# A change to a kernel

A Trainium2 kernel in raw Bass. Each change is traced through the code before it is run; then its result is given, and at the end why.

## The inputs

From the reference program:

~~~python
kernel_name = 'mk_decoder_postln_d1_seqx_r4_331bc4'
~~~

The reference program's inputs, by name, type and shape:

~~~text
x: float32 [16, 112, 1024]
ctx_4096: float32 [16, 375, 1024]
L0_attn_Wqkv: float32 [1024, 768]
L0_attn_bqkv: float32 [768]
L0_attn_Wo: float32 [256, 1024]
L0_attn_bo: float32 [1024]
L0_xattn_Wq: float32 [1024, 1024]
L0_xattn_bq: float32 [1024]
L0_xattn_Wk: float32 [1024, 1024]
L0_xattn_bk: float32 [1024]
L0_ffn_gate_qweight: int32 [128, 2752]
L0_ffn_gate_scales: float32 [8, 2752]
L0_ffn_gate_qzeros: int32 [8, 344]
L0_ffn_gate_g_idx: int32 [1024]
L0_ffn_up_qweight: int32 [128, 2752]
L0_ffn_up_scales: float32 [8, 2752]
L0_ffn_up_qzeros: int32 [8, 344]
L0_ffn_up_g_idx: int32 [1024]
L0_ffn_down_qweight: int32 [344, 1024]
L0_ffn_down_scales: float32 [21, 1024]
L0_ffn_down_qzeros: int32 [21, 128]
L0_ffn_down_g_idx: int32 [2752]
~~~

## The kernel

This version passes the check below. Parts that the changes do not touch are left out, as marked.

~~~python
from contextlib import ExitStack
import numpy as np
import concourse.bass as bass
from concourse import mybir
F32 = mybir.dt.float32
F16 = mybir.dt.float16
BF16 = mybir.dt.bfloat16
I32 = mybir.dt.int32
U32 = mybir.dt.uint32
ALU = mybir.AluOpType
ACT = mybir.ActivationFunctionType
AX = mybir.AxisListType
RMAX = bass.bass_isa.ReduceOp.max
P = 128
EPS = 1e-5
PASSES = ((0, 0), (0, 1), (1, 0))
def decoder_layer(nc, t_in, out):
    x_d, ctx_d = t_in["x"], t_in["ctx_4096"]
    NB, S, D = x_d.shape
    CTX = ctx_d.shape[1]
    HD = t_in["L0_attn_Wo"].shape[0]
    FF = t_in["L0_ffn_gate_qweight"].shape[1]
    GU = t_in["L0_ffn_gate_scales"].shape[0]
    GD = t_in["L0_ffn_down_scales"].shape[0]
    KC = D // P
    HC = HD // P
    GB = 4
    NG = NB // GB
    TG = GB * S
    NT = NB * S
    NI = -(-FF // P)
    FP = NI * P
    LASTC = FF - (NI - 1) * P
    TT = NT // P
    HALF = 512
    CP = [min(P, CTX - c * P) for c in range(-(-CTX // P))]
    CC = len(CP)
    XS = 1024.0
    XF = 256.0
    NP = 4
    NF = NT // 2
    OPS = 7
# ... lines 43 to 49 left out
    h_d = nc.dram_tensor("h_scratch", (TT, P, NI, 2, P), F16).ap()
    tabr_d = nc.dram_tensor("table_scratch", (2, 4 * GU, FF), BF16).ap()
# ... lines 52 to 54 left out
    with ExitStack() as ctx:
        def sem(name):
            return ctx.enter_context(nc.semaphore(name))
        def sb(name, shape, dt):
            return ctx.enter_context(nc.sbuf_tensor(name, shape, dt))
        ARENA = 203 * 1024
        arena = sb("arena", [P, ARENA // 4], F32)
        def carve(byte, shape, dt):
            size = {F32: 4, I32: 4, U32: 4, F16: 2, BF16: 2}[dt]
            n = int(np.prod(shape)) * size
            assert byte % 4 == 0 and n % 4 == 0 and byte + n <= ARENA, (byte, n)
            v = arena[:, byte // 4:(byte + n) // 4]
            if dt is not F32:
                v = v.bitcast(dt)
            if len(shape) == 2:
                v = v.rearrange("p (a b) -> p a b", b=shape[1])
            elif len(shape) == 3:
                v = v.rearrange("p (a b c) -> p a b c", b=shape[1], c=shape[2])
            elif len(shape) == 4:
                v = v.rearrange("p (a b c d) -> p a b c d", b=shape[1], c=shape[2], d=shape[3])
            return v
# ... lines 76 to 79 left out
        at_xt = at_xs + 2 * D * 4
        at_yo = at_xt + KC * TG * 4
# ... lines 82 to 85 left out
        CTXP = CC * P
        at_pt3 = at_ctxt + KC * CTXP * 4
        at_ub = at_pt3 + CC * S * 4
        x2t = carve(at_x2t, [2, KC, NT], F16)
        wk = carve(at_x2t, [KC, D], F32)
        wq = [carve(at_x2t + KC * D * 4 + i * KC * P * 4, [KC, P], F32) for i in range(2)]
        sel = [carve(at_tab + m * 4 * P, [2, P], BF16) for m in range(2)]
        tabc = [carve(at_tab + 8 * P + s * 8 * P, [2, 2 * P], BF16) for s in range(2)]
# ... lines 94 to 152 left out
        assert at_xb + 2 * sum(NX) + 2 + 2 * FP <= at_tab
# ... lines 154 to 156 left out
        wgu = [None, None]
        wgu[0] = carve(at_f, [4 * OPS, 2, P], F16)
        at_f += OPS * 8 * P * 2
        wf32 = carve(at_f, [OPS * HALF], F32)
# ... lines 161 to 166 stand in the diff
        at_f += NT * 4
        wgu[1] = carve(at_f, [4 * OPS, 2, P], F16)
        at_spare = at_f + 8 * D
        at_f += OPS * 8 * P * 2
        wds = [carve(at_f + i * 4 * D, [2, D], F16) for i in range(2)]
        at_f += 8 * D
        h_f = carve(at_f, [TG], F32)
        g_a = [carve(at_f + (1 + i) * TG * 4, [TG], F32) for i in range(2)]
        g_b, g_c, g_d = [carve(at_f + (3 + i) * TG * 4, [TG], F32) for i in range(3)]
        g_act = g_a[0]
        up_c = wf32[:, D:D + TG]
# ... lines 178 to 183 left out
        NWT = 14
# ... lines 185 to 187 left out
        WD_GROUPS = ((0, 4), (4, 7), (7, 11), (11, NWT), (NWT, NWT + 3), (NWT + 3, NI - 2))
        def wd_in(lo, hi):
            if lo >= NWT:
                return wdb[:, lo - NWT:hi - NWT]
            k, first = lo // (NWT // 2), lo // (NWT // 2) * (NWT // 2)
# ... lines 193 to 211 left out
        inv_g, sc_u, inv_d, ghu = col("inv_g"), col("sc_u"), col("inv_d"), col("ghu")
        rowid, nib, four = col("rowid", 1), col("nib", 1), col("masks", KC)
# ... lines 214 to 226 left out
        psum = ctx.enter_context(nc.psum_tensor("psum", [P, 8 * 512], F32))
        bk = [psum[:, i * 512:(i + 1) * 512] for i in range(8)]
# ... lines 229 to 275 left out
        s_y3 = sem("sum3_ready"); s_hi = sem("x2_hi_ready"); s_lo = sem("x2_lo_ready")
        s_x2t = sem("x2T_in"); s_x2f = sem("x2_f32_permuted")
        s_qw = [sem(f"qw_in{i}") for i in range(2)]; s_tc = [sem(f"tabc_in{i}") for i in range(2)]
        s_qd = sem("qw_down_in")
        s_ga = sem("gather_in_psum"); s_wf = sem("weights_f32_ready"); s_dq = sem("dequant_step")
        s_z = sem("no_low_part"); s_wh = sem("weights_hi_ready"); s_wl = sem("weights_lo_ready")
        s_uo = sem("last_up_copied"); s_gp = sem("gate_in_psum"); s_up = sem("up_in_psum")
        s_si = sem("silu_ready"); s_hf = sem("h_f32_ready"); s_hh = sem("h_hi_ready"); s_hl = sem("h_lo_ready")
        s_ho = [sem(f"h_out{i}") for i in range(2)]
# ... lines 285 to 297 left out
        s_wds, WS0 = s_xs[2:4], 16 * NG
# ... lines 299 to 310 left out
        def is_last(i):
            return isinstance(i, int) and i == NI - 1
        def chunk_in(n, c):
            return (32 if c == CC - 1 else 16) * (n + 1)
        def known(n, limit):
            return isinstance(n, int) and n < limit
        def batches(g, has):
            for b in range(GB):
                n = g * GB + b
# ... lines 320 to 325 stand in the diff
        def pair(i, k):
            return [2 * i + k] if i < NP and k < 2 else []
        MIXED_ORDER = (2, 0, 3, 1)
        def half_of(p, i):
            t = MIXED_ORDER[p] if mixed(i) else p
            return t, t // 2, p < 2 if mixed(i) else p % 2 == 0
        T = {}
        @block.vector
        def _(dve):
            for i in range(2):
                dve.sem_inc(s_yout[i], 16)
                dve.sem_inc(s_x1o[i], 16)
                dve.sem_inc(s_ho[i], 32)
                dve.sem_inc(s_fin[i], 16)
            dve.sem_inc(s_hf, 2)
            dve.sem_inc(s_hl, 1)
            dve.sem_inc(s_hh, 1)
# ... lines 343 to 605 left out
            def context_max(n, c):
                dve.wait_ge(s_cx[c], chunk_in(n, c))
                ins = dve.tensor_reduce(cmx[0:CP[c], c:c + 1], cx[0:CP[c], c, :], AX.X, ALU.max,
# ... lines 609 to 616 left out
            def context_factor(n, b, undo=True):
                k = [1]
                def step(ins):
                    ins.then_inc(s_cf, 1)
# ... lines 621 to 629 left out
            def context_lo(n, b, c):
                dve.wait_ge(s_ch, CC * n + c + 1)
                dve.scalar_tensor_tensor(cxp[b % 2][0:CP[c], c, 1, :], cx[0:CP[c], c, :], fc[0:CP[c], b:b + 1],
                                         cxp[b % 2][0:CP[c], c, 0, :], ALU.mult, ALU.subtract).then_inc(s_cl, 1)
            def probs_lo(n):
                dve.wait_ge(s_ph, n + 1)
                for c in range(CC):
# ... lines 637 to 642 stand in the diff
                dve.reciprocal(rc3[0:S, b:b + 1], rs3[0:S, b:b + 1]).then_inc(s_rc3, 1)
# ... lines 644 to 648 left out
                if not known(n, 2):
                    dve.wait_ge(s_lo, n - 1)
                for h in range(2):
                    cols = slice(h * HALF, (h + 1) * HALF)
                    dve.wait_ge(s_at, 2 * n + h + 1)
                    dve.scalar_tensor_tensor(y[:, cols], bk[6 + h][0:S, :], rc3[0:S, b:b + 1],
                                             xr3[0:S, b % 2, cols], ALU.mult, ALU.add).then_inc(s_y3, 1)
# ... lines 656 to 661 left out
            def cross_attention(g, more):
                for b, n, has in batches(g, more):
# ... lines 664 to 668 left out
                    if has(1) and not known(n, 1):
# ... lines 670 to 674 left out
                    probs_lo(n)
# ... lines 676 to 682 stand in the diff
            k = [0]
            def factor_step(ins):
                ins.then_inc(s_fs, 1)
                k[0] += 1
                dve.wait_ge(s_fs, k[0])
            def largest_of_m(lo, hi, to):
                dve.wait_ge(s_me, 2 + hi)
                factor_step(dve.tensor_reduce(mgp[:, to:to + 1], m32[:, lo:hi, :].rearrange("p a b -> p (a b)"), AX.X,
# ... lines 691 to 723 left out
            for c in reversed(range(KC)):
                dve.wait_ge(s_mh, KC - c)
                dve.scalar_tensor_tensor(mp[:, c, 1, :], m32[:, c, :], fm, mp[:, c, 0, :], ALU.mult,
                                         ALU.subtract).then_inc(s_ml, 1)
            dve.wait_ge(s_ub, 1)
            dve.tensor_copy(u_b[0:S, :], psum[0:S, 2048:3072]).then_inc(s_ube, 1)
# ... lines 730 to 734 left out
            cross_attention(0, True)
# ... lines 736 to 772 stand in the diff
                count = CM0 + 3 * (j - NP)
                dve.wait_ge(s_wf, q)
                dve.wait_ge(s_cmb, count + 1)
                dve.tensor_tensor(s1, u1, u2, ALU.add).then_inc(s_cmb, 1)
                dve.tensor_tensor(u1, g1, u1, ALU.subtract)
                dve.wait_ge(s_cmb, count + 2)
# ... lines 779 to 806 stand in the diff
                    dve.scalar_tensor_tensor(xabp[i][0:S, 1, :], tsum[i][0:S, :], XF, xabp[i][0:S, 0, :],
# ... lines 808 to 814 stand in the diff
                for p in pair(i, 0):
                    sum_lo(p)
                hidden(i, 1)
                if more:
                    scaled(q + 1, 1, s_cmb if mixed(i + 1) else None)
                    masked(down_no(i), 2, s, i)
# ... lines 821 to 858 left out
            def mixed_chunk(i, s, e):
# ... lines 860 to 882 left out
                dequant(down_no(i), 2, s, i)
# ... lines 884 to 886 left out
                hidden_f32(i, 2, g_d, g_c)
                hidden_lo(i, 2)
                up_first(v, 1, bank)
# ... lines 890 to 897 stand in the diff
            with dve.Fori(NP // 2, NI // 2 - 1) as e:
# ... lines 899 to 902 left out
            with dve.Fori(0, TT // 2) as e:
                for s in range(2):
# ... lines 905 to 907 left out
                    for c in range(2):
                        cols = slice(c * HALF, (c + 1) * HALF)
# ... lines 910 to 915 left out
        def _(pool):
# ... lines 917 to 963 left out
            def m_chunk(e, i):
# ... lines 965 to 968 left out
                for k, w in enumerate((D // 2, D // 4, D // 8)):
                    pool.wait_ge(s_uc, 4 * m + k + 1)
                    to = part[:, 0:w] if w > P else acc_u[:, bass.ds(m * P, P)]
                    pool.tensor_tensor(to, part[:, 0:w], part[:, w:2 * w], ALU.add).then_inc(s_uc, 1)
                pool.wait_ge(s_uc, 4 * m + 4)
                pool.tensor_tensor(part, wk[:, bass.ds(m, 1), :].rearrange("p o d -> p (o d)"),
                                   bqc[:, bass.ds(m, 1)].to_broadcast([P, D]), ALU.mult).then_inc(s_pu, 1)
# ... lines 976 to 982 left out
            def g_lo(k, y, q):
                t = slice(q * 2 * S, (q + 1) * 2 * S)
                pool.wait_ge(s_ge, k + 1)
                pool.tensor_tensor(gtp[:, 1, y, t], g_f, gtp[:, 0, y, t], ALU.subtract).then_inc(s_gl, 1)
# ... lines 987 to 992 stand in the diff
                        inverse_std(NB + n - 1, S)
# ... lines 994 to 1003 stand in the diff
                g_lo(y, y, 0)
# ... lines 1005 to 1008 left out
            def low_part_of_last(q):
                pool.wait_ge(s_wl, q)
                pool.memset(wds[1][LASTC:P, 1, :], 0.0).then_inc(s_z, 1)
                pool.wait_ge(s_z, 1)
# ... lines 1013 to 1034 stand in the diff
                (one1, one2), (two1, two2) = [
                    [x[0:S, :].rearrange("p (q c) -> p q c", c=KC)[:, :, h * KC // 2:(h + 1) * KC // 2] for h in range(2)]
                    for x in xab]
                three, one, minus_four, two = [tsum[k][0:S, h * HALF:(h + 1) * HALF].rearrange("p (c q) -> p q c", q=P)
# ... lines 1039 to 1041 left out
                pool.tensor_tensor(three, two2, two1, ALU.subtract).then_inc(s_tb, 1)
                pool.tensor_tensor(one, two1, one1, ALU.subtract).then_inc(s_tb, 1)
# ... lines 1044 to 1046 left out
                pool.tensor_tensor(minus_four, one2, two, ALU.subtract).then_inc(s_tb, 1)
# ... lines 1048 to 1077 left out
        def _(act):
# ... lines 1079 to 1134 left out
            def g_out(k, y, q):
                act.wait_ge(s_g, k + 1)
                act.activation(gtp[:, 0, y, q * 2 * S:(q + 1) * 2 * S], bk[2 + y % 2][:, 0:2 * S], ACT.Identity,
                               scale=kg, bias=v2s[:, y:y + 1])
# ... lines 1139 to 1142 left out
            def context_hi(n, b, c):
                if c == 0:
                    act.wait_ge(s_cf, 4 * n + 4)
                act.activation(cxp[b % 2][0:CP[c], c, 0, :], cx[0:CP[c], c, :], ACT.Identity,
                               scale=fc[0:CP[c], b:b + 1]).then_inc(s_ch, 1)
            def x2_hi(n, b):
# ... lines 1149 to 1151 left out
                act.activation(x2f[0:S, :].rearrange("p (c q) -> p c q", c=KC),
                               yo[0:S, b % 2, :].rearrange("p (q c) -> p c q", c=KC), ACT.Identity,
                               scale=XF).then_inc(s_x2f, 1)
                if not known(n, 1):
                    act.wait_ge(s_x2t, 16 * n)
                act.wait_ge(s_x2f, n + 1)
                act.activation(x2p[0:S, 0, :], x2f[0:S, :], ACT.Identity).then_inc(s_hi, 1)
            def probs_hi(n):
                act.wait_ge(s_pt3, n + 1)
# ... lines 1161 to 1166 stand in the diff
                    act.activation(sp_[0:S, 0:CTX], sp_[0:S, 0:CTX], ACT.Exp, bias=nm3[0:S, :],
                                   accum_out=rs3[0:S, b:b + 1]).then_inc(s_ex3, 1)
                    if has(2):
                        g_out(KC + 4 * n + 1, 4 * (b % 2) + 1, 1 - b // 2)
                    probs_hi(n)
                    if has(2):
# ... lines 1173 to 1178 stand in the diff
                        for c in range(CC):
                            context_hi(n + 2, (b + 2) % GB, c)
# ... lines 1181 to 1193 left out
            act.activation(c0[0:S, :], bk[6][0:S, KC:KC + 1], ACT.Identity).then_inc(s_v2e, 1)
            act.wait_ge(s_fs, T["fm"])
            act.wait_ge(s_me, KC + 2)
            for c in reversed(range(KC)):
                if c < KC - 2:
                    act.wait_ge(s_ml, KC - 2 - c)
                act.activation(mp[:, c, 0, :], m32[:, c, :], ACT.Identity, scale=fm).then_inc(s_mh, 1)
            act.wait_ge(s_fs, T["g"])
            act.wait_ge(s_tabo, 16 * 12)
            act.wait_ge(s_selo, 16)
            for y in range(KC):
                g_out(y, y, 0)
                if y == 0:
                    act.wait_ge(s_t, T["sel"])
                if y < CC:
                    context_hi(1, 1, y)
            g_out(KC, 0, 1)
            cross_attention(0, True)
# ... lines 1212 to 1246 stand in the diff
                    if p:
                        act.wait_ge(s_tt[i], TT0 + 16 * p)
                    act.activation(xabp[i][0:S, 0, :], tsum[i][0:S, :], ACT.Identity, scale=XF).then_inc(s_th, 1)
            def high_sums(q, s):
                act.wait_ge(s_wf, q + 1)
                high_of_operands(s, 4, OPS)
# ... lines 1253 to 1259 stand in the diff
                    sum_hi(p)
                hidden(i, 1)
                if more and not mixed(i + 1):
                    high_part(q + 1, 1 - s, 1)
# ... lines 1264 to 1267 left out
                hidden(i, 2)
# ... lines 1269 to 1279 left out
            def mixed_chunk(i, s, e):
# ... lines 1281 to 1290 left out
                hidden_hi(i, 1)
# ... lines 1292 to 1295 left out
                high_part(down_no(i), s, 2, e)
                act.wait_ge(s_ad, AD0 + 7 * v + 5)
                silu(2, g_c)
                act.wait_ge(s_ad, AD0 + 7 * v + 6)
# ... lines 1300 to 1307 stand in the diff
            with act.Fori(NP // 2, NI // 2 - 1) as e:
                for s in range(2):
# ... lines 1310 to 1313 left out
        def _(pe):
            def transposed_rows(g, places):
                for k in places:
# ... lines 1317 to 1321 left out
                    for b in range(GB):
                        mm = pe.transpose(bk[xt_bank[k % 4]][:, b * S:(b + 1) * S], xs[0:S, b, KC - 1 - k::KC],
                                          ident[0:S, 0:S])
                    mm.then_inc(s_xt, 1)
            def product(out, pairs, last=None):
                for k, (a, r) in enumerate(pairs):
                    mm = pe.matmul(out, a, r, start=(k == 0), stop=(k == len(pairs) - 1))
                return mm
            pe.wait_ge(s_const, 4)
            def self_attention(g, more):
                pe.wait_ge(s_xl, KC * (g + 1))
                if known(g, 1):
                    for c in reversed(range(KC)):
                        pe.wait_ge(s_wpl, KC - c)
                        for f in range(2):
                            for w, a in PASSES:
                                mm = pe.matmul(bk[2 + f][:, 0:TG], wqp[:, c, w, f * P:(f + 1) * P], xtp[:, a, c, :],
# ... lines 1339 to 1429 left out
            for h in range(2):
                mm = pe.matmul(psum[0:S, 2048 + h * HALF:2048 + (h + 1) * HALF], ones[:].to_broadcast([P, S]),
# ... lines 1432 to 1440 left out
            def logits(n, b):
# ... lines 1442 to 1444 left out
                product(bk[5][0:S, 0:CTX], [(gtp[:, w, c, b * S:(b + 1) * S], cxt[b % 2][:, a, c, 0:CTX])
                                            for c in range(KC) for w, a in PASSES]).then_inc(s_l, 1)
            def probs_t(n):
# ... lines 1448 to 1450 left out
                for r in range(CC):
                    mm = pe.transpose(bk[4][0:CP[r], r * P:r * P + S], sp_[0:S, r * P:r * P + CP[r]],
                                      ident[0:S, 0:S])
                mm.then_inc(s_pt3, 1)
            def attended(n, b):
                pe.wait_ge(s_pl, n + 1)
                if known(n, 1):
                    pe.wait_ge(s_v2e, 1)
                    pe.wait_ge(s_cf, 4 + 1)
                else:
                    pe.wait_ge(s_y3, 2 * n)
# ... lines 1462 to 1477 stand in the diff
                    g_chunk(KC + 4 * n + 4)
            pe.wait_ge(s_me, KC + 2)
            pe.wait_ge(s_x1t[0], 32)
            for c in reversed(range(KC)):
                pe.wait_ge(s_ml, KC - c)
                for y in range(2):
                    for w, a in PASSES:
                        mm = pe.matmul(bk[2 + y][:, 0:2 * S], mp[:, c, w, y * P:(y + 1) * P], x1t[:, a, c, 0:2 * S],
                                       start=(c == KC - 1 and (w, a) == PASSES[0]),
                                       stop=(c == 0 and (w, a) == PASSES[-1]))
                    if c == 0:
                        mm.then_inc(s_g, 1)
            for k in range(2, KC + 1):
                g_chunk(k)
# ... lines 1492 to 1516 stand in the diff
            def gather_down(q, i):
                pe.wait_ge(s_sc, 16 * (i + 1))
                free_banks(q)
                for h in range(2):
                    for k, base in enumerate((2048, 3072)):
                        rows_ = slice(64 * k, 64 * k + 64)
                        mm = pe.matmul(psum[:, base + h * HALF:base + (h + 1) * HALF], selc[rows_, :],
# ... lines 1524 to 1542 stand in the diff
                        gather_gu(3 * i + 3, 1, 1 - s, e + s)
                    if t == (3 if joint else 2):
                        gather_down(down_no(i), i)
            WEIGHTS = dict(G1=0, G2=1, S3=2, U2=3, S1=4, S2=5, S4=6)
            def rows_operand(name, a, c, b):
                cols = slice(b * TG, (b + 1) * TG)
# ... lines 1549 to 1553 left out
            def seventh(out, s, weights, rows_, b):
                at = 4 * WEIGHTS[weights]
                product(out, [(wgu[s][:, at + c, w, :], rows_operand(rows_, a, c, b))
                              for c in range(KC // 2) for w, a in PASSES]).then_inc(s_pr, 1)
            def mixed_chunk(i, s, e):
                last = known(i, NI) and i == NI - 2
                for b in range(2):
# ... lines 1561 to 1569 left out
                    if b == 0:
# ... lines 1571 to 1574 left out
                        pe.wait_ge(s_wl, 3 * i + 1)
# ... lines 1576 to 1583 left out
                    if b == 0 and not last:
                        gather_gu(3 * i + 3, 1, 1 - s, e + s)
                    pe.wait_ge(s_cp, CP0 + v + 1)
                    seventh(bank[0], s, "S4", "X22", b)
                    pe.wait_ge(s_ad, AD0 + 7 * v + 1)
# ... lines 1589 to 1600 stand in the diff
            for i in range(2):
                pe.wait_ge(s_tt[i], TT0 + 4 * NB)
            with pe.Fori(NP // 2, NI // 2 - 1) as e:
# ... lines 1604 to 1611 left out
            def down_chunk(s, i, c):
                passes = PASSES if i < NI - 1 else ((0, 0), (1, 0))
                for w, a in passes:
                    mm = pe.matmul(bk[2 * s + c], ht[s][:, i, a, :], weights_of(i, w, c),
                                   start=(i == 0 and (w, a) == PASSES[0]), stop=(i == NI - 1 and (w, a) == passes[-1]))
                return mm
            def first_tile():
                pe.wait_ge(s_hf, 4 * NI + 1)
                for i in range(NI):
# ... lines 1621 to 1626 left out
                    for c in range(2):
                        if i == 0 and c == 1:
                            pe.wait_ge(s_hf, 4 * NI + 2)
                        mm = down_chunk(0, i, c)
# ... lines 1631 to 1649 left out
        def _(sp):
# ... lines 1651 to 1777 left out
            def load_x2t(n):
# ... lines 1779 to 1786 stand in the diff
                        if has(2):
                            load_ctx(n + 2, c)
                        if c == 0 and not known(n, 1):
                            store_x2(n - 1, (b + 1) % 2)
                    if has(1):
                        if not known(n, 1):
# ... lines 1793 to 1796 left out
                        for c in range(CC):
# ... lines 1798 to 1804 stand in the diff
                    if has(2):
                        sp.wait_ge(s_y3, 2 * (n + 1))
# ... lines 1807 to 1822 stand in the diff
            cross_attention(NG - 1, False)
            def load_down(i, w):
                rows8 = t_in["L0_ffn_down_qweight"][bass.ds(i * (P // 8), w // 8), :]
                for at in range(0, P, w):
                    sp.dma_start(wbuf_d.bitcast(I32)[at:at + w, :], rows8.unsqueeze(1).to_broadcast([w // 8, 8, D])
                                 ).then_inc(s_qd, 16)
                sp.dma_start(selc, seld_d[bass.ds(i, 1)].rearrange("o q c -> q (o c)")).then_inc(s_sc, 16)
            def load_first_tile():
                sp.wait_ge(s_ho[0], 32 * NI)
                sp.dma_start(ht[0][:, 0:NI - 1], h_d[0, :, 0:NI - 1]).then_inc(s_h0, 16)
            def store_wd(i, s):
                sp.dma_start(wd_d[bass.ds(i, 1)].rearrange("o p x -> p (o x)"),
                             wds[s].rearrange("p l d -> p (l d)")).then_inc(s_wds[s], 16)
            def load_wd(k):
                lo, hi = WD_GROUPS[k]
                sp.dma_start(wd_in(lo, hi).rearrange("p i l d -> p i (l d)"),
                             wd_d[lo:hi].rearrange("i p x -> p i x")).then_inc(s_wdl[k], 16)
# ... lines 1840 to 1852 left out
            def store_h(i, u):
                half = slice(u * TT // 2, (u + 1) * TT // 2)
                for l in range(2):
                    of = h_st[:, l, u * NT // 2:(u + 1) * NT // 2].rearrange("p (t c) -> p t c", c=P)
                    to = h_d[half, :, bass.ds(i, 1), l, :].rearrange("t p o c -> p t (o c)")
# ... lines 1858 to 1966 left out
    arrays, t_in = {}, {}
# ... lines 1968 to 1970 left out
        t_in[name] = nc.dram_tensor(f"in_{name}", a.shape, _mybir.dt.from_np(a.dtype), kind="ExternalInput").ap()
# ... lines 1972 to 1975 left out
~~~

## The check

Each version is built for the chip and then run in the instruction-level simulator with its race detector on. The run must end, and the outputs must be finite and agree with the reference within bounds. A version can fail by a data race, a semaphore race, a deadlock, NaN or inf, wrong values, a read of memory that it has not written, or a refusal by the build. The simulator fills memory that was never written with NaN and refuses most reads of bytes that still belong to an earlier tile.

## Change 1, to the kernel above

~~~diff
--- before.py
+++ after.py
@@ -161,6 +161,8 @@
         at_f += OPS * HALF * 4
         qw = [[carve(at_f + (s * 2 + m) * 4 * P, [P], U32) for m in range(2)] for s in range(2)]
         at_f += 16 * P
+        qw_first = [carve(at_xt + KC * CTXP * 4 + m * 4 * P, [P], U32) for m in range(2)]
+        assert at_xt + KC * CTXP * 4 + 8 * P <= at_yo
         wbuf_d = carve(at_f, [D], F32)
         at_f += 4 * D
         h_st = carve(at_f, [2, NT], F16)
@@ -320,6 +322,8 @@
                 yield b, n, (lambda k, b=b: has or b + k < GB)
         def mixed(i):
             return not isinstance(i, int) or NP <= i < NI - 1
+        def strips_of(q):
+            return psum[:, 0:2048] if known(q, 2) else psum[:, 2048:4096]
         def mixed_banks(s, b):
             return [bk[(2 * s + 3 * b + k) % 4][:, 0:TG] for k in range(4)]
         NPAIR = NB // 2
@@ -637,6 +641,60 @@
                     ins = dve.scalar_tensor_tensor(pt3[0:CP[c], 1, c, :], bk[4][0:CP[c], c * P:c * P + S], XS,
                                                    pt3[0:CP[c], 0, c, :], ALU.mult, ALU.subtract)
                 ins.then_inc(s_pl, 1)
+            def masked(q, kind, s, e):
+                if kind < 2:
+                    w = wf32[:, kind * D:(kind + 1) * D]
+                    dve.wait_ge(s_qw[s], 32 * (e + 1))
+                    if not isinstance(q, int) or q >= 2:
+                        dve.wait_ge(s_wh, q - 1)
+                        dve.wait_ge(s_wl, q - 1)
+                    words = qw_first if known(q, 2) else qw[s]
+                    dve.tensor_tensor(w.bitcast(U32).rearrange("p (j n) -> p j n", j=8),
+                                      words[kind].unsqueeze(1).to_broadcast([P, 8, P]),
+                                      four.bitcast(U32).unsqueeze(2).to_broadcast([P, 8, P]),
+                                      ALU.bitwise_and).then_inc(s_dq, 1)
+                else:
+                    w = wbuf_d
+                    dve.wait_ge(s_qd, 16 * (NI + 1) if is_last(e) else 16 * (e + 1))
+                    dve.tensor_scalar(w.bitcast(U32), w.bitcast(U32), nib.bitcast(U32), 15,
+                                      ALU.logical_shift_right, ALU.bitwise_and).then_inc(s_dq, 1)
+            def scaled(q, kind, done=None):
+                w = wbuf_d if kind == 2 else wf32[:, kind * D:(kind + 1) * D]
+                scales, zeros = psum[:, 2048:3072], psum[:, 3072:4096]
+                if kind < 2:
+                    w = w.rearrange("p (k r c) -> p r k c", k=2, r=4)
+                    strips = strips_of(q).rearrange("p (r k h c) -> p r k h c", r=4, k=2, h=2)
+                    scales, zeros = strips[:, :, :, 0, :], strips[:, :, :, 1, :]
+                dve.wait_ge(s_ga, q + 1)
+                dve.wait_ge(s_dq, 2 * q + 1)
+                dve.tensor_tensor(w, w.bitcast(U32), zeros, ALU.subtract).then_inc(s_dq, 1)
+                dve.wait_ge(s_dq, 2 * q + 2)
+                dve.tensor_tensor(w, w, scales, ALU.mult).then_inc(s_wf if done is None else done, 1)
+            def dequant(q, kind, s, e):
+                masked(q, kind, s, e)
+                scaled(q, kind)
+            def hidden_f32(i, p, up, gate):
+                n = LASTC if is_last(i) else P
+                dve.wait_ge(s_si, 4 * i + p + 1)
+                dve.wait_ge(s_hh, 4 * i + p + 1)
+                dve.wait_ge(s_hl, 4 * i + p + 1)
+                dve.scalar_tensor_tensor(h_f[0:n, :], up[0:n, :], sc_u[0:n, :], gate[0:n, :], ALU.mult,
+                                         ALU.mult).then_inc(s_hf, 1)
+            def hidden_lo(i, p):
+                n = LASTC if is_last(i) else P
+                t, u, first = half_of(p, i)
+                if first:
+                    dve.wait_ge(s_ho[u], 32 * (i + 1))
+                dve.wait_ge(s_hh, 4 * i + p + 2)
+                cols = slice(t * TG, (t + 1) * TG)
+                dve.tensor_tensor(h_st[0:n, 1, cols], h_f[0:n, :], h_st[0:n, 0, cols], ALU.subtract).then_inc(s_hl, 1)
+            def hidden(i, t):
+                if is_last(i):
+                    dve.wait_ge(s_uo, t + 1)
+                else:
+                    dve.wait_ge(s_up, 4 * i + t + 1)
+                hidden_f32(i, t, up_c if is_last(i) else bk[2 + t % 2][:, 0:TG], g_act)
+                hidden_lo(i, t)
             def add_attended(n, b):
                 y = yo[0:S, b % 2, :]
                 dve.wait_ge(s_ex3, n + 1)
@@ -676,7 +734,13 @@
                     if has(2):
                         context_max(n + 2, 1)
                         context_max(n + 2, 2)
+                    if known(n, NB) and n == NB - 2:
+                        dequant(0, 0, 0, 0)
+                    if known(n, NB) and n == NB - 1:
+                        hidden(0, 0)
                     add_attended(n, b)
+                    if known(n, NB) and n == NB - 2:
+                        dequant(1, 1, 0, 0)
                     if has(2):
                         context_largest(n + 2)
                         context_factor(n + 2, (b + 2) % GB)
@@ -736,37 +800,6 @@
             with dve.Fori(1, NG - 1) as g:
                 cross_attention(g, True)
             cross_attention(NG - 1, False)
-            def masked(q, kind, s, e):
-                if kind < 2:
-                    w = wf32[:, kind * D:(kind + 1) * D]
-                    dve.wait_ge(s_qw[s], 32 * (e + 1))
-                    if not isinstance(q, int) or q >= 2:
-                        dve.wait_ge(s_wh, q - 1)
-                        dve.wait_ge(s_wl, q - 1)
-                    dve.tensor_tensor(w.bitcast(U32).rearrange("p (j n) -> p j n", j=8),
-                                      qw[s][kind].unsqueeze(1).to_broadcast([P, 8, P]),
-                                      four.bitcast(U32).unsqueeze(2).to_broadcast([P, 8, P]),
-                                      ALU.bitwise_and).then_inc(s_dq, 1)
-                else:
-                    w = wbuf_d
-                    dve.wait_ge(s_qd, 16 * (NI + 1) if is_last(e) else 16 * (e + 1))
-                    dve.tensor_scalar(w.bitcast(U32), w.bitcast(U32), nib.bitcast(U32), 15,
-                                      ALU.logical_shift_right, ALU.bitwise_and).then_inc(s_dq, 1)
-            def scaled(q, kind, done=None):
-                w = wbuf_d if kind == 2 else wf32[:, kind * D:(kind + 1) * D]
-                scales, zeros = psum[:, 2048:3072], psum[:, 3072:4096]
-                if kind < 2:
-                    w = w.rearrange("p (k r c) -> p r k c", k=2, r=4)
-                    strips = psum[:, 2048:4096].rearrange("p (r k h c) -> p r k h c", r=4, k=2, h=2)
-                    scales, zeros = strips[:, :, :, 0, :], strips[:, :, :, 1, :]
-                dve.wait_ge(s_ga, q + 1)
-                dve.wait_ge(s_dq, 2 * q + 1)
-                dve.tensor_tensor(w, w.bitcast(U32), zeros, ALU.subtract).then_inc(s_dq, 1)
-                dve.wait_ge(s_dq, 2 * q + 2)
-                dve.tensor_tensor(w, w, scales, ALU.mult).then_inc(s_wf if done is None else done, 1)
-            def dequant(q, kind, s, e):
-                masked(q, kind, s, e)
-                scaled(q, kind)
             def weight_sums(q, j):
                 part = [wf32[:, k * HALF:(k + 1) * HALF] for k in range(OPS)]
                 g1, g2, u1, u2, s1, s2, s4 = part
@@ -779,28 +812,6 @@
                 dve.tensor_tensor(s2, s1, g1, ALU.subtract).then_inc(s_cmb, 1)
                 dve.wait_ge(s_cmb, count + 3)
                 dve.tensor_tensor(s4, g2, s2, ALU.subtract).then_inc(s_wf, 1)
-            def hidden_f32(i, p, up, gate):
-                n = LASTC if is_last(i) else P
-                dve.wait_ge(s_si, 4 * i + p + 1)
-                dve.wait_ge(s_hh, 4 * i + p + 1)
-                dve.wait_ge(s_hl, 4 * i + p + 1)
-                dve.scalar_tensor_tensor(h_f[0:n, :], up[0:n, :], sc_u[0:n, :], gate[0:n, :], ALU.mult,
-                                         ALU.mult).then_inc(s_hf, 1)
-            def hidden_lo(i, p):
-                n = LASTC if is_last(i) else P
-                t, u, first = half_of(p, i)
-                if first:
-                    dve.wait_ge(s_ho[u], 32 * (i + 1))
-                dve.wait_ge(s_hh, 4 * i + p + 2)
-                cols = slice(t * TG, (t + 1) * TG)
-                dve.tensor_tensor(h_st[0:n, 1, cols], h_f[0:n, :], h_st[0:n, 0, cols], ALU.subtract).then_inc(s_hl, 1)
-            def hidden(i, t):
-                if is_last(i):
-                    dve.wait_ge(s_uo, t + 1)
-                else:
-                    dve.wait_ge(s_up, 4 * i + t + 1)
-                hidden_f32(i, t, up_c if is_last(i) else bk[2 + t % 2][:, 0:TG], g_act)
-                hidden_lo(i, t)
             def sum_lo(p):
                 for i in (1, 0):
                     dve.wait_ge(s_th, TH0 + 2 * p + 2 - i)
@@ -808,7 +819,8 @@
                                              ALU.mult, ALU.subtract).then_inc(s_tl, 1)
             def chunk(i, s, e, more):
                 q = 3 * i + 2
-                hidden(i, 0)
+                if not known(i, 1):
+                    hidden(i, 0)
                 if more:
                     dequant(q, 0, 1 - s, e + s)
                     masked(q + 1, 1, 1 - s, e + s)
@@ -890,8 +902,6 @@
                 summed(v, 7)
                 hidden_f32(i, 3, g_b, g_a[1])
                 hidden_lo(i, 3)
-            dequant(0, 0, 0, 0)
-            dequant(1, 1, 0, 0)
             normalise(NB - 1, (NB - 1) % 2)
             for i in range(NP):
                 chunk(i, i % 2, i // 2, True)
@@ -987,6 +997,20 @@
             def x2_lo(n):
                 pool.wait_ge(s_hi, n + 1)
                 pool.tensor_tensor(x2p[0:S, 1, :], x2f[0:S, :], x2p[0:S, 0, :], ALU.subtract).then_inc(s_lo, 1)
+            def low_of_operands(s, lo, hi):
+                dst = wgu[s][:, lo * 4:hi * 4, :, :]
+                return pool.tensor_tensor(dst[:, :, 1, :], wf32[:, lo * HALF:hi * HALF].rearrange("p (c n) -> p c n", n=P),
+                                          dst[:, :, 0, :], ALU.subtract)
+            def low_part(q, s, kind, sums=False):
+                pool.wait_ge(s_wh, q + 1)
+                if kind == 2:
+                    ins = pool.tensor_tensor(wds[s][:, 1, :], wbuf_d, wds[s][:, 0, :], ALU.subtract)
+                elif sums:
+                    low_of_operands(s, 4, OPS)
+                    ins = low_of_operands(s, 2, 4)
+                else:
+                    ins = low_of_operands(s, 2 * kind, 2 * kind + 2)
+                ins.then_inc(s_wl, 1)
             def cross_attention(g, more):
                 for b, n, has in batches(g, more):
                     if not known(n, 1):
@@ -994,10 +1018,14 @@
                     if has(2):
                         for k in range(3):
                             g_lo(KC + 4 * n + k, 4 * (b % 2) + k, 1 - b // 2)
+                    if known(n, NB) and n == NB - 1:
+                        low_part(1, 0, 1)
                     if not known(n, 1):
                         x2_lo(n - 1)
                     if has(2):
                         g_lo(KC + 4 * n + 3, 4 * (b % 2) + 3, 1 - b // 2)
+                    if known(n, NB) and n == NB - 2:
+                        low_part(0, 0, 0)
             pool.wait_ge(s_mm, 2)
             pool.partition_all_reduce(magr, mag, P, RMAX).then_inc(s_mf, 1)
             for y in range(KC):
@@ -1013,22 +1041,6 @@
                 pool.wait_ge(s_wh, q + 1)
                 pool.tensor_tensor(wds[1][0:LASTC, 1, :], wbuf_d[0:LASTC, :], wds[1][0:LASTC, 0, :],
                                    ALU.subtract).then_inc(s_wl, 1)
-            def low_of_operands(s, lo, hi):
-                dst = wgu[s][:, lo * 4:hi * 4, :, :]
-                return pool.tensor_tensor(dst[:, :, 1, :], wf32[:, lo * HALF:hi * HALF].rearrange("p (c n) -> p c n", n=P),
-                                          dst[:, :, 0, :], ALU.subtract)
-            def low_part(q, s, kind, sums=False):
-                pool.wait_ge(s_wh, q + 1)
-                if kind == 2:
-                    ins = pool.tensor_tensor(wds[s][:, 1, :], wbuf_d, wds[s][:, 0, :], ALU.subtract)
-                elif sums:
-                    low_of_operands(s, 4, OPS)
-                    ins = low_of_operands(s, 2, 4)
-                else:
-                    ins = low_of_operands(s, 2 * kind, 2 * kind + 2)
-                ins.then_inc(s_wl, 1)
-            for m in range(2):
-                low_part(m, 0, m)
             inverse_std(2 * NB - 1, S)
             x2_lo(NB - 1)
             def row_sums(p):
@@ -1161,6 +1173,33 @@
                 for c in range(CC):
                     ins = act.activation(pt3[0:CP[c], 0, c, :], bk[4][0:CP[c], c * P:c * P + S], ACT.Identity, scale=XS)
                 ins.then_inc(s_ph, 1)
+            def high_of_operands(s, lo, hi):
+                return act.activation(wgu[s][:, lo * 4:hi * 4, 0, :],
+                                      wf32[:, lo * HALF:hi * HALF].rearrange("p (c n) -> p c n", n=P), ACT.Identity)
+            def high_part(q, s, kind, stored=None):
+                act.wait_ge(s_wf, q + 1)
+                if kind == 2:
+                    if stored is not None:
+                        act.wait_ge(s_wds[s], WS0 + 16 * stored)
+                    act.activation(wds[s][:, 0, :], wbuf_d, ACT.Identity).then_inc(s_wh, 1)
+                else:
+                    high_of_operands(s, 2 * kind, 2 * kind + 2).then_inc(s_wh, 1)
+            def hidden_hi(i, p):
+                n = LASTC if is_last(i) else P
+                t, u, first = half_of(p, i)
+                if first:
+                    act.wait_ge(s_ho[u], 32 * (i + 1))
+                act.wait_ge(s_hf, 4 * i + p + 3)
+                act.activation(h_st[0:n, 0, t * TG:(t + 1) * TG], h_f[0:n, :], ACT.Identity).then_inc(s_hh, 1)
+            def hidden(i, t):
+                joint = is_last(i)
+                n = LASTC if joint else P
+                act.wait_ge(s_gp, 4 * (i if i < NP else NP) + t + 1)
+                act.wait_ge(s_hf, 4 * i + t + 2)
+                act.activation(g_act[0:n, :], bk[t % 2][0:n, 0:TG], ACT.Silu, scale=inv_g[0:n, :]).then_inc(s_si, 1)
+                if joint:
+                    act.activation(up_c[0:n, :], bk[t % 2][P - n:P, 0:TG], ACT.Identity).then_inc(s_uo, 1)
+                hidden_hi(i, t)
             def cross_attention(g, more):
                 for b, n, has in batches(g, more):
                     act.wait_ge(s_lm, n + 1)
@@ -1173,6 +1212,11 @@
                         g_out(KC + 4 * n + 2, 4 * (b % 2) + 2, 1 - b // 2)
                     if not known(n, 1):
                         x2_hi(n - 1, b + 1)
+                    if known(n, NB) and n == NB - 2:
+                        for m in range(2):
+                            high_part(m, 0, m)
+                    if known(n, NB) and n == NB - 1:
+                        hidden(0, 0)
                     if has(2):
                         g_out(KC + 4 * n + 3, 4 * (b % 2) + 3, 1 - b // 2)
                         act.wait_ge(s_at, 2 * n + 2)
@@ -1212,35 +1256,8 @@
             with act.Fori(1, NG - 1) as g:
                 cross_attention(g, True)
             cross_attention(NG - 1, False)
-            def high_of_operands(s, lo, hi):
-                return act.activation(wgu[s][:, lo * 4:hi * 4, 0, :],
-                                      wf32[:, lo * HALF:hi * HALF].rearrange("p (c n) -> p c n", n=P), ACT.Identity)
-            def high_part(q, s, kind, stored=None):
-                act.wait_ge(s_wf, q + 1)
-                if kind == 2:
-                    if stored is not None:
-                        act.wait_ge(s_wds[s], WS0 + 16 * stored)
-                    act.activation(wds[s][:, 0, :], wbuf_d, ACT.Identity).then_inc(s_wh, 1)
-                else:
-                    high_of_operands(s, 2 * kind, 2 * kind + 2).then_inc(s_wh, 1)
             def silu(p, gate, n=P):
                 act.activation(gate[0:n, :], gate[0:n, :], ACT.Silu, scale=inv_g[0:n, :]).then_inc(s_si, 1)
-            def hidden_hi(i, p):
-                n = LASTC if is_last(i) else P
-                t, u, first = half_of(p, i)
-                if first:
-                    act.wait_ge(s_ho[u], 32 * (i + 1))
-                act.wait_ge(s_hf, 4 * i + p + 3)
-                act.activation(h_st[0:n, 0, t * TG:(t + 1) * TG], h_f[0:n, :], ACT.Identity).then_inc(s_hh, 1)
-            def hidden(i, t):
-                joint = is_last(i)
-                n = LASTC if joint else P
-                act.wait_ge(s_gp, 4 * (i if i < NP else NP) + t + 1)
-                act.wait_ge(s_hf, 4 * i + t + 2)
-                act.activation(g_act[0:n, :], bk[t % 2][0:n, 0:TG], ACT.Silu, scale=inv_g[0:n, :]).then_inc(s_si, 1)
-                if joint:
-                    act.activation(up_c[0:n, :], bk[t % 2][P - n:P, 0:TG], ACT.Identity).then_inc(s_uo, 1)
-                hidden_hi(i, t)
             def sum_hi(p):
                 for i in (1, 0):
                     act.wait_ge(s_tb, TB0 + 4 * p + 4 - 2 * i)
@@ -1253,7 +1270,8 @@
                 high_of_operands(s, 2, 4).then_inc(s_wh, 1)
             def chunk(i, s, more):
                 q = 3 * i + 2
-                hidden(i, 0)
+                if not known(i, 1):
+                    hidden(i, 0)
                 if more:
                     high_part(q, 1 - s, 0)
                 for p in pair(i, 0):
@@ -1300,8 +1318,6 @@
                 silu(3, g_a[1])
                 hidden_hi(i, 2)
                 hidden_hi(i, 3)
-            for m in range(2):
-                high_part(m, 0, m)
             x2_hi(NB - 1, 1)
             for i in range(NP):
                 chunk(i, i % 2, True)
@@ -1462,16 +1478,55 @@
                 for h in range(2):
                     product(bk[6 + h][0:S, :], [(pt3[0:CP[r], w, r, :], cxp[b % 2][0:CP[r], r, a, h * HALF:(h + 1) * HALF])
                                                 for r in range(CC) for w, a in PASSES]).then_inc(s_at, 1)
+            def free_banks(q):
+                if not isinstance(q, int) or q > 0:
+                    pe.wait_ge(s_wf, q)
+            def gather_strips(q, pieces):
+                free_banks(q)
+                for j in range(8):
+                    r, k = j % 4, j // 4
+                    rows_ = slice(32 * r, 32 * r + 32)
+                    out = strips_of(q)[:, 512 * r + 256 * k:512 * r + 256 * k + 256]
+                    for m, table, lo, hi in pieces:
+                        to, of = out, table[rows_, m, :]
+                        if hi - lo < P:
+                            to = out.rearrange("p (h c) -> p h c", h=2)[:, :, lo:hi]
+                            of = of.rearrange("p (h c) -> p h c", h=2)[:, :, 0:hi - lo]
+                        mm = pe.matmul(to, sel[m][rows_, k, :], of, start=True, stop=True)
+                mm.then_inc(s_ga, 1)
+            def gather_gu(q, m, s, e):
+                pe.wait_ge(s_tc[s], 128 * (e + 1))
+                gather_strips(q, [(m, tabc[s], 0, P)])
+            def chunk_product(i, s, t, m, done):
+                cols = slice(t * TG, (t + 1) * TG)
+                if t == 0:
+                    pe.wait_ge(s_wl, max(3 * i, 1) + m)
+                product(bk[2 * m + t % 2][:, 0:TG],
+                        [(wgu[s][:, m * KC + c, w, :], x2t[:, a, c, cols])
+                         for c in range(KC) for w, a in PASSES]).then_inc(done, 1)
             def cross_attention(n):
                 b = n % GB
                 logits(n, b)
+                if n == NB - 1:
+                    pe.wait_ge(s_x2t, 16 * (NB - GB))
+                    free_banks(2)
+                    chunk_product(0, 0, 0, 0, s_gp)
                 if n + 2 < NB:
                     g_chunk(KC + 4 * n + 1)
                     g_chunk(KC + 4 * n + 2)
                 probs_t(n)
                 if n + 2 < NB:
                     g_chunk(KC + 4 * n + 3)
+                if n == NB - 2:
+                    pe.wait_ge(s_t, T["sel"])
+                    pe.wait_ge(s_re, NB)
+                    pe.wait_ge(s_ge, KC * NB // 2)
+                    gather_gu(0, 0, 0, 0)
+                if n == NB - 1:
+                    chunk_product(0, 0, 0, 1, s_up)
                 attended(n, b)
+                if n == NB - 2:
+                    gather_gu(1, 1, 0, 0)
                 if n + 2 < NB:
                     largest_of_context(n + 2)
                 if n + 3 < NB:
@@ -1492,25 +1547,6 @@
             pe.wait_ge(s_ube, 1)
             for n in range(NB):
                 cross_attention(n)
-            def free_banks(q):
-                if not isinstance(q, int) or q > 0:
-                    pe.wait_ge(s_wf, q)
-            def gather_strips(q, pieces):
-                free_banks(q)
-                for j in range(8):
-                    r, k = j % 4, j // 4
-                    rows_ = slice(32 * r, 32 * r + 32)
-                    out = psum[:, 2048 + 512 * r + 256 * k:2048 + 512 * r + 256 * k + 256]
-                    for m, table, lo, hi in pieces:
-                        to, of = out, table[rows_, m, :]
-                        if hi - lo < P:
-                            to = out.rearrange("p (h c) -> p h c", h=2)[:, :, lo:hi]
-                            of = of.rearrange("p (h c) -> p h c", h=2)[:, :, 0:hi - lo]
-                        mm = pe.matmul(to, sel[m][rows_, k, :], of, start=True, stop=True)
-                mm.then_inc(s_ga, 1)
-            def gather_gu(q, m, s, e):
-                pe.wait_ge(s_tc[s], 128 * (e + 1))
-                gather_strips(q, [(m, tabc[s], 0, P)])
             def gather_last(q, s, e):
                 pe.wait_ge(s_tc[s], 128 * (e + 1))
                 gather_strips(q, [(m, tabc[s], m * LASTC, (m + 1) * LASTC) for m in range(2)])
@@ -1524,19 +1560,17 @@
                                        tab_d[rows_, h * HALF:(h + 1) * HALF], start=True, stop=True)
                 mm.then_inc(s_ga, 1)
             def chunk(i, s, e, more):
-                pe.wait_ge(s_wl, max(3 * i, 1))
                 joint = is_last(i)
-                for t in range(4):
-                    cols = slice(t * TG, (t + 1) * TG)
+                for t in range(1 if known(i, 1) else 0, 4):
                     if t == 3:
                         pe.wait_ge(s_x2t, 16 * NB)
                     pe.wait_ge(s_hf, 4 * i + t + 1)
-                    for m, done in ((0, s_gp), (1, s_up))[:1 if joint else 2]:
-                        if t == 0 and m == 1:
-                            pe.wait_ge(s_wl, max(3 * i, 1) + 1)
-                        product(bk[2 * m + t % 2][:, 0:TG],
-                                [(wgu[s][:, m * KC + c, w, :], x2t[:, a, c, cols])
-                                 for c in range(KC) for w, a in PASSES]).then_inc(done, 1)
+                    chunk_product(i, s, t, 0, s_gp)
+                    if i == 0 and t == 1:
+                        pe.wait_ge(s_y3, 2 * NB)
+                        gather_gu(2, 0, 1, 1)
+                    if not joint:
+                        chunk_product(i, s, t, 1, s_up)
                     if t == 0 and more:
                         gather_gu(3 * i + 2, 0, 1 - s, e + s)
                     if t == 1 and more:
@@ -1589,12 +1623,7 @@
                     seventh(bank[1], s, "G2", "X21", b)
                     pe.wait_ge(s_ad, AD0 + 7 * v + 4)
                     seventh(bank[2], s, "U2", "T4", b)
-            pe.wait_ge(s_y3, 2 * NB)
-            pe.wait_ge(s_t, T["sel"])
             pe.wait_ge(s_tin[2], 32)
-            gather_gu(0, 0, 0, 0)
-            gather_gu(1, 1, 0, 0)
-            pe.wait_ge(s_x2t, 16 * (NB - GB))
             for i in range(NP):
                 chunk(i, i % 2, i // 2, True)
             pe.wait_ge(s_hf, 4 * NP + 2)
@@ -1779,8 +1808,22 @@
                 sp.wait_ge(s_lo, n + 1)
                 sp.dma_start_transpose(x2t.rearrange("p l k t -> p (l k) t")[:, :, bass.ds(n * S, S)],
                                        x2p[0:S, :, :].rearrange("p l d -> p (l d)")).then_inc(s_x2t, 16)
+            def load_chunk(i, s, w):
+                for m, name in enumerate(("gate", "up")):
+                    to = qw[s][m][:, 0:w] if w == P else qw[s][0][:, m * w:(m + 1) * w]
+                    if known(i, 1):
+                        to = qw_first[m]
+                    sp.dma_start(to, t_in[f"L0_ffn_{name}_qweight"][:, bass.ds(i * P, w)].bitcast(
+                        U32)).then_inc(s_qw[s], 16)
+                for r in range(4):
+                    for lo, hi in ((0, 3 * GU), (3 * GU, 4 * GU)):
+                        at = 0 if lo == 0 else P
+                        sp.dma_start(tabc[s][32 * r + lo:32 * r + hi, :, at:at + w],
+                                     tabr_d[:, lo:hi, bass.ds(i * P, w)].rearrange("m g c -> g m c")).then_inc(s_tc[s], 16)
             def cross_attention(g, more):
                 for b, n, has in batches(g, more):
+                    if known(n, NB) and n == NB - 2:
+                        load_chunk(0, 0, P)
                     for c in range(CC):
                         if has(1):
                             sp.wait_ge(s_cl, CC * (n + 1) + c + 1)
@@ -1798,7 +1841,6 @@
                             load_cxt(c, (b + 1) % 2)
                     if not has(1):
                         sp.wait_ge(s_l, NB)
-                        load_chunk(0, 0, P)
                         load_chunk(1, 1, P)
                     if not known(n, 1):
                         load_x2t(n - 1)
@@ -1807,16 +1849,6 @@
                         load_residual(n + 2, (b + 2) % GB)
                     if known(n, 3):
                         load_x1t(5 + n)
-            def load_chunk(i, s, w):
-                for m, name in enumerate(("gate", "up")):
-                    to = qw[s][m][:, 0:w] if w == P else qw[s][0][:, m * w:(m + 1) * w]
-                    sp.dma_start(to, t_in[f"L0_ffn_{name}_qweight"][:, bass.ds(i * P, w)].bitcast(
-                        U32)).then_inc(s_qw[s], 16)
-                for r in range(4):
-                    for lo, hi in ((0, 3 * GU), (3 * GU, 4 * GU)):
-                        at = 0 if lo == 0 else P
-                        sp.dma_start(tabc[s][32 * r + lo:32 * r + hi, :, at:at + w],
-                                     tabr_d[:, lo:hi, bass.ds(i * P, w)].rearrange("m g c -> g m c")).then_inc(s_tc[s], 16)
             cross_attention(0, True)
             with sp.Fori(1, NG - 1) as g:
                 cross_attention(g, True)
~~~

### Trace

1. The hunks, in order.
 - Allocation: `qw_first`, two [P] U32 words at `at_xt + KC*CTXP*4`, with an assert.
 - `strips_of(q)`: banks 0-3 for q = 0, 1; banks 4-7 otherwise.
 - DVE: `masked`, `scaled`, `dequant`, `hidden*` move up. `dequant(0)`, `dequant(1)` go into n = NB-2 and `hidden(0,0)` into n = NB-1; `chunk(0)` drops its `hidden(0,0)`.
 - Pool: `low_part(0)` goes to n = NB-2, `low_part(1)` to n = NB-1.
 - ACT: both `high_part` calls go to n = NB-2, `hidden(0,0)` to n = NB-1.
 - PE: gathers 0 and 1 go to n = NB-2, the t = 0 products to n = NB-1; `chunk(0)` starts at t = 1 with a new call `gather_gu(2, 0, 1, 1)`. The block before the chunk loop loses its `s_y3`, `s_t` and `s_x2t` waits.
 - SP: `load_chunk(0, 0, P)` moves to the start of n = NB-2.

2. `qw_first`: are its bytes written under that name before the read? SP's `if known(i, 1): to = qw_first[m]` writes both words, +16 each on `s_qw[0]`. `masked(0,0,0,0)` waits `s_qw[s], 32 * (e + 1)` = 32, which both loads must complete. `masked(1,1,0,0)` picks `qw_first` again because q = 1 < 2. The assert bounds it below `at_yo`. Other tenants of that range sit in lines left out. The names and counts agree.

3. Table rows for chunk 0: 4 × 2 DMAs of 16 give `s_tc[0]` = 128, and gathers 0 and 1 wait 128*(0+1). The table scratch is read earlier than before; SP has already waited on `s_cl` in preceding trips, and those follow `context_hi`, which ACT issues after `act.wait_ge(s_tabo, 16 * 12)`. Ordered.

4. Do banks 0-3 collide in gather 0? The `g_out` reads use `bk[2 + y % 2]`. The g chunks number KC + 4(NB-2); with KC = 8 that is 4NB, equal to `KC * NB // 2`, which PE waits on `s_ge`. No g chunk is issued at n = NB-2. `s_re` at NB covers another access whose lines are left out. The Trainium skill on PSUM says that two engines meeting in one bank and quadrant raise an error, so gather 1 over the same banks matters: `free_banks(1)` waits `s_wf` ≥ 1, which DVE's last read of strips 0 increments. Gate product 0 into bank 0 waits `free_banks(2)`, `s_wf` ≥ 2. Attention keeps banks 4, 5, 6, 7. Closed.

5. Can the n = NB-2 trip stall? PE: `probs_t`, gather 0, `attended`, gather 1. DVE: `probs_lo`, `dequant(0)` (`s_ga` 1, `s_dq` 1 then 2, `s_wf` 1), `add_attended`, `dequant(1)` (`s_ga` 2, `s_dq` 3 then 4, `s_wf` 2). `attended` needs `s_pl`, incremented before `dequant(0)`; gather 1 needs `s_wf` 1, incremented before `add_attended`. ACT's `high_part(0)`, `high_part(1)` need `s_wf` 1 and 2, and Pool's `low_part(0)` needs `s_wh` 1. No cycle.

6. The n = NB-1 trip: PE's gate product waits `s_wl` ≥ max(0,1)+0 = 1, from Pool's previous trip. After `probs_t`, the up product waits `s_wl` ≥ 2; Pool's `low_part(1)` needs `s_wh` 2. `s_x2t` at 16*(NB-4) is a clean wait because `x2_hi` waits for transpose n-1 before `x2p` is rewritten. ACT `hidden(0,0)`: `s_gp` 1, `s_hf` 2 (preset), then `s_si` 1; `hidden_hi` waits `s_hf` 3, given by DVE `hidden_f32`, which waits `s_si` 1, `s_hh` 1, `s_hl` 1. `hidden_lo` waits `s_hh` 2. PE's `attended(NB-1)` depends on none of this beyond the products, and DVE's `add_attended` follows. The trip completes.

7. Relocated waits in PE `chunk`: the old opening `s_wl` wait of max(3i,1) is now in `chunk_product` at t = 0, m = 0, and the m = 1 wait is the same value plus one. For i = 0 both were taken at n = NB-1. Closed.

8. `chunk(0, 0, 0, True)` on PE: the t = 0 branch `gather_gu(3 * i + 2, 0, 1 - s, e + s)` no longer runs for i = 0. For that trip it was `gather_gu(2, 0, 1, 0)`, since e + s = 0 + 0. The replacement is `gather_gu(2, 0, 1, 1)`. Its wait is `pe.wait_ge(s_tc[s], 128 * (e + 1))`, so `s_tc[1]` ≥ 256. Is 256 available by then?

9. The printed increments of `s_tc[s]` are all in `load_chunk`: 8 × 16 = 128 per call. `load_chunk(1, 1, P)` at n = NB-1 takes `s_tc[1]` to 128. The next call with s = 1 would be chunk 3's, which overwrites `tabc[1]` and `qw[1]`. Those must hold chunk 1 until gathers 2 and 3 and DVE's masks 2 and 3 have used them. Gather 2 is the very instruction held back.

10. Does the index convention permit another reading? DVE in `chunk(0)` calls `dequant(q, 0, 1 - s, e + s)` = `dequant(2, 0, 1, 0)`, waiting `s_qw[1]` at 32, one load. PE's later `gather_gu(3 * i + 3, 1, 1 - s, e + s)` in the same chunk waits `s_tc[1]` at 128 for the same table. For i = 1 the call is `gather_gu(5, 0, 0, 1)`, where e = 1 does mean the second load of slot 0. So 256 means the second load of slot 1, chunk 3.

11. Following the stall: PE stops before gather 2 and `s_ga` stays at 2. DVE's `scaled(2, ...)` waits `s_ga` ≥ 3. ACT's `high_part(2)` waits `s_wf` ≥ 3. PE's up product for t = 1 sits behind the stall, so `s_up` stays at 1 and `hidden(0, 1)` stops as well. SP's lines that issue chunk 3's load are left out; any ordering that protects `tabc[1]` waits on PE's progress, and an unordered load would have been a race in the passing code.

12. Weighing: the bank sharing, `qw_first` and early hidden step close by printed waits, apart from arena aliasing in lines left out. The wait for 256 on `s_tc[1]`, with 128 obtainable, is met on every schedule. The forecast is a hang in the first feed-forward chunk, PE waiting for table rows whose load depends on PE going on.

Verdict before the run: it deadlocks (chance of passing: 5 in 100).

### Result

The version deadlocked.

~~~text
DeadlockException: Deadlock detected!
simulate(): machine quiescent with 9 timeline(s) still parked — deadlock:
  Core 0: DVE waits for PE, PE waits for SP, SP waits for DVE.
  The program has branches, so an instruction said to be still to come may never run.
  Core 0: DVE is stuck at I-1848 (EventSemaphore, just before kernel.py:670): gather_in_psum (Sem231) is 2 and must be >= 3. PE I-8240 (Matmult, kernel.py:1495) would add 1, but comes 8 instructions after I-8232, where PE is stuck; 20 more instructions would add to it.
  Core 0: PE is stuck at I-8232 (EventSemaphore, just before kernel.py:1495): tabc_in1 (Sem229) is 128 and must be >= 256. SP I-11199 (DMACopy, kernel.py:1821) would add 16, but comes 18 instructions after I-11173, where SP is stuck; 31 more instructions would add to it.
  Core 0: SP is stuck at I-11173 (DmaTransposeAnt, kernel.py:1879): wo_hi_ready (Sem123) is 2 and must be >= 3. DVE I-1857 (TensorScalarPtr, kernel.py:818) would add 1, but comes 5 instructions after I-1848, where DVE is stuck; 15 more instructions would add to it.
  Core 0: ACT is stuck at I-4119 (Activation, kernel.py:1177): weights_f32_ready (Sem232) is 2 and must be >= 3. DVE I-1851 (TensorTensor, kernel.py:672) would add 1, but comes 2 instructions after I-1848, where DVE is stuck; 20 more instructions wo
~~~

## Trying a fix

Steps 8 to 11 found this fault. PE, at I-8232, wants `tabc_in1` at 256 from `gather_gu(2, 0, 1, 1)`; one `load_chunk(1, 1, P)` gives 128. DVE's wait for `gather_in_psum` 3 and ACT's for `weights_f32_ready` 3 follow. The last argument must be 0, chunk 1's load.

~~~diff
--- before.py
+++ after.py
@@ -1569,5 +1569,5 @@
                     if i == 0 and t == 1:
                         pe.wait_ge(s_y3, 2 * NB)
-                        gather_gu(2, 0, 1, 1)
+                        gather_gu(2, 0, 1, 0)
                     if not joint:
                         chunk_product(i, s, t, 1, s_up)
~~~

With e = 0 the wait becomes 128 on `s_tc[1]`, which the eight table loads of `load_chunk(1, 1, P)` supply, and it agrees with `gather_gu(3, 1, 1, 0)` later in the same chunk. The wait for `s_y3` at `2 * NB` keeps banks 4 to 7 free of attention before the gather. What remains is a second fault hidden by the hang, such as `qw_first` over bytes of a left-out tenant, or an unordered bank reuse; both look less likely than a pass. Chance of passing: 87 in 100.

The patched version passed the check.

The pass confirms that the 256 wait caused the stall and that no second fault hid behind it in the simulator; the patched version was not run on a chip. The patch cures the fault: gather 2 now waits for chunk 1's load, which it reads. It gives up no part of the change and adds no order. Writing `1 - s, e + s` at the same call would do equally. `qw_first` was not tested alone.

## Why change 1 failed

The rule comes from the code: a wait scaled by a load index may ask only for loads that can be issued before the waiter proceeds. Before the change, `e + s` in the t = 0 call computed that index from the trip. A chip would stall too: engines meet only through semaphores, and the Trainium skill on debugging hangs names unsatisfiable waits as a cause (not run on a chip).

The trace in hindsight. Steps 8 to 10 decided it, and they hold: the index of the replaced call and the count that one load delivers settle the outcome.

Step 11 rested on left-out SP lines and inferred that chunk 3's load depends on PE; the message supplies the path, through a transpose waiting on DVE, which waits on PE. Steps 2 and 12 left arena aliasing of `qw_first` open; the patched version keeps that buffer and passes, so the check found no fault there, in the simulator only. Step 12 says too much where it closes the bank sharing by printed waits: step 4 took the access that `s_re` covers on trust, since its lines are left out.

To carry over. When a call moves and its computed arguments become literals, recompute each from the values at the original call, and check that a wait scaled by a load index asks only for loads that can be issued before the waiter proceeds.
